# A change to a kernel

A Trainium2 kernel in raw Bass. Each change is traced through the code before it is run; then its result is given, and at the end why.

## The kernel

This version passes the check below. Parts that the changes do not touch are left out, as marked.

~~~python
from contextlib import ExitStack
import concourse.bass as bass
from concourse import mybir
ALU = mybir.AluOpType
ACT = mybir.ActivationFunctionType
AX_X = mybir.AxisListType.X
F32 = mybir.dt.float32
F32R = mybir.dt.float32r
F16 = mybir.dt.float16
F8 = mybir.dt.float8e4
P = 128
BANK = 512
T = 128
CHUNKS = 2
BT = CHUNKS * T
LN_EPS = 1e-5
NORM_EPS = 1e-6
F32_EPS = 2.0 ** -23
QKV_CLIP = 1e-5
FFN_EPS = 1e-10
MAGIC = 1.5 * 2.0 ** 23
Y_SCALE = 2.0 ** 10
FFN, QKV, PROJ = 0, 1, 2
DMA = 16
def numbered(events):
    return {event: n + 1 for n, event in enumerate(events)}
def program(nc, x, qkv_w, qkv_norm_w, proj_w, proj_norm_w, norm_w, decay, ffn_w, ffn_b, out):
    batch, seq, C = x.shape
    H = decay.shape[0]
    D = C // H
    NCB = C // P
    HALF = C // BANK
    CPH = NCB // HALF
    NB = batch * seq // BT
    NCHUNK = seq // T
    assert 2 * D == P and T == P and C == HALF * BANK and seq % BT == 0 and HALF == CHUNKS == 2
    PR = NCB
    x_rows = x.rearrange("b n c -> (b n) c")
    out_rows = out.rearrange("b n c -> (b n) c")
    with ExitStack() as ctx:
        def sb(name, shape, dt=F32):
            return ctx.enter_context(nc.sbuf_tensor(name, shape, dt))
        def ps(name, shape):
            return ctx.enter_context(nc.psum_tensor(name, shape, F32))
        def sem(name):
            return ctx.enter_context(nc.semaphore(name))
# ... lines 47 to 57 left out
        Q_OFF, K_OFF = 0, PR * BT
        V_OFF = K_OFF + PR * BT
        QL_OFF = V_OFF + CHUNKS * C
        ST_OFF = QL_OFF + 2 * C
        SM_OFF = ST_OFF + 2 * PR * P
        SQ_OFF = SM_OFF + H * T
        RAW = (SQ_OFF + 2 * PR * T) // C
# ... lines 65 to 74 left out
        sq = arena[:, SQ_OFF:RAW * C].rearrange("p (k r t) -> p k r t", k=2, r=PR)
        raw = arena[:, :].rearrange("p (n c) -> p n c", c=C)
        sq_sum = sb("sq_sum", [P, CHUNKS, 2, T])
# ... lines 78 to 85 left out
        cols = sb("cols", [P, 3, NCB])
# ... lines 87 to 99 left out
        NG = 3
        ring = ps("ring", [P, NG, BANK])
# ... lines 102 to 111 left out
        s_cols_made, s_neg, s_tables = sem("cols_made"), sem("decay_negated"), sem("tables_made")
# ... lines 113 to 121 left out
        s_y, s_yt, s_ahi, s_alo, s_bf, s_bhi, s_blo = (
            sem(n) for n in ("y_made", "y_turned", "a_hi_made", "a_lo_made", "b_full_made", "b_hi_made", "b_lo_made"))
# ... lines 124 to 128 left out
        s_sq, s_ohi, s_olo, s_sqw, s_red = (
            sem(n) for n in ("sq_made", "o_hi_made", "o_lo_made", "sq_weighted", "sq_summed"))
        s_sqt, s_gvar, s_gpow, s_gamma = sem("sq_total_ps"), sem("gamma_var"), sem("gamma_pow"), sem("gamma_made")
        s_pr, s_m, s_add = sem("proj_ps"), sem("gated"), sem("out_added")
        def chunk(i, c):
            return i * CHUNKS + c
        def is_first(g):
            return g % NCHUNK == 0
        def is_last(g):
            return g % NCHUNK == NCHUNK - 1
        def passes_on(g):
            return g - g // NCHUNK
        def takes_over(g):
            return g - (g + NCHUNK - 1) // NCHUNK
        def of_half(i, c, h):
            return chunk(i, c) * HALF + h + 1
        QKV_TILES = 3 * NCB
# ... lines 146 to 148 left out
        FREE_FROM = QL_OFF // C
# ... lines 150 to 166 left out
        N_MEAN = (NCB, QKV_TILES, NCB)
        FIRST = (0, 2 * NCB, NCB)
        CLIP = (0.0, QKV_CLIP, QKV_CLIP)
        means = [FFN, PROJ, QKV]
        tot_at = {which: n + 1 for n, which in enumerate(means)}
        INV_FFN, FFN_SCALED, INV_PROJ, INV_QKV, ALPHA = 3, 4, 7, 10, 12
        ring_uses = [("mean", FFN), ("mean", PROJ)]
        ring_uses += [("y", 0, c, h) for c in range(CHUNKS) for h in range(HALF)]
        ring_uses += [("ffn", 0, 0, 0), ("ffn", 0, 0, 1), ("mean", QKV), ("ffn", 0, 1, 0), ("ffn", 0, 1, 1)]
        ring_uses += [("qk", 0, j) for j in range(PR)] + [("v", 0, 0, 0), ("v", 0, 0, 1)]
        for i in range(NB):
            if i > 0:
                for j in range(PR):
                    ring_uses.append(("qk", i, j))
                    if j == 1:
                        ring_uses.append(("total", i - 1, 1))
                    if j in (2, 4):
                        ring_uses.append(("proj", i - 1, 1, j // 2 - 1))
                ring_uses += [("v", i, 0, 0), ("v", i, 0, 1)]
            for c in range(CHUNKS):
                if i > 0:
                    ring_uses.append(("ffn", i, c, 0))
                if not is_last(chunk(i, c)):
                    ring_uses += [("k", i, c, 0), ("k", i, c, 1)]
                if i > 0:
                    ring_uses.append(("ffn", i, c, 1))
                if c == 0:
                    for h in range(HALF):
                        ring_uses += [("y", i + 1, 0, h)] * (i + 1 < NB) + [("v", i, 1, h)]
                else:
                    ring_uses += [("y", i + 1, 1, h) for h in range(HALF) if i + 1 < NB]
                    ring_uses += [("total", i, 0), ("proj", i, 0, 0), ("proj", i, 0, 1)]
        ring_uses += [("total", NB - 1, 1), ("proj", NB - 1, 1, 0), ("proj", NB - 1, 1, 1)]
        ring_n = {use: n for n, use in enumerate(ring_uses)}
        def bank_of(*use):
            return ring_n[use] % NG
        def emptied(use):
            kind = use[0]
            if kind == "mean":
                return s_scale, {FFN: 1, PROJ: 5, QKV: 8}[use[1]]
            if kind == "y":
                return s_alo, of_half(*use[1:])
            if kind == "ffn":
                return s_z, of_half(*use[1:])
            if kind == "qk":
                return (s_q, CPH * use[1] + use[2] + 1) if use[2] < CPH else (s_k, CPH * use[1] + use[2] - CPH + 1)
            if kind == "v":
                return s_v, of_half(*use[1:])
            if kind == "k":
                return s_kl, HALF * passes_on(chunk(use[1], use[2])) + use[3] + 1
            if kind == "total":
                return s_gvar, 2 * chunk(use[1], use[2]) + 2
            return s_m, of_half(*use[1:])
        def emptied_before(*use):
            n = ring_n[use]
            return emptied(ring_uses[n - NG]) if n >= NG else None
        def over_tokens(col, n):
            return col.unsqueeze(2).to_broadcast([P, col.shape[1], n])
        def tensor_program(pe):
            def free_bank(*use):
                if (by := emptied_before(*use)) is not None:
                    pe.wait_ge(*by)
                return bank_of(*use)
            def mean(which):
                b = free_bank("mean", which)
                if which == FFN:
                    pe.wait_ge(s_ones, 5)
                pe.wait_ge(s_tot, tot_at[which])
                pe.matmul(ring[:, b, 0:1], mean_sq[:, :], wtot[:, which:which + 1],
                          start=True, stop=True).then_inc(s_tot_ps, 1)
            def turn_weights(key):
# ... lines 238 to 241 left out
                for half in range(HALF):
                    into = turn_banks[(2 * n - 2 + half) % 4]
                    if n > 2:
                        pe.wait_ge(s_wout_act if half == 0 else s_wout_dve, n - 2)
                    for j in range(CPH):
                        cb = half * CPH + j
                        ins = pe.transpose(into[:, j * P:(j + 1) * P], raw[:, slot, cb * P:(cb + 1) * P], ident[:, :])
                    ins.then_inc(s_turned, 1)
            def turn_y(i, c, half):
                pe.wait_ge(s_y, chunk(i, c) + 1)
                b = free_bank("y", i, c, half)
                for j in range(CPH):
                    cb = half * CPH + j
                    ins = pe.transpose(ring[:, b, j * P:(j + 1) * P], y[:, cb * P:(cb + 1) * P], ident[:, :])
                ins.then_inc(s_yt, 1)
            def ffn(i, c, half):
                ts = slice(c * T, (c + 1) * T)
                cs = slice(half * BANK, (half + 1) * BANK)
                if (i, c, half) == (0, 0, 0):
                    pe.wait_ge(s_wout_act, NCB)
                    pe.wait_ge(s_wout_dve, NCB)
                pe.wait_ge(s_alo, of_half(i, c, 1))
                b = free_bank("ffn", i, c, half)
                for cb in range(NCB):
                    for part in (a_hi, a_lo):
                        ins = pe.matmul(ring[:, b, :], part[:, cb, ts], ffn_q[:, cb, cs],
                                        start=(cb == 0 and part is a_hi), stop=(cb == NCB - 1 and part is a_lo))
                ins.then_inc(s_ffn, 1)
# ... lines 270 to 283 left out
            def project_v(i, c, half):
                ts = slice(c * T, (c + 1) * T)
                cs = slice(half * BANK, (half + 1) * BANK)
                if i == 0 and c == 0:
                    pe.wait_ge(s_wout_act, tile_n["qkv", 2 * NCB + (half + 1) * CPH - 1])
                    pe.wait_ge(s_wout_dve, tile_n["qkv", 2 * NCB + (half + 1) * CPH - 1])
                b = free_bank("v", i, c, half)
                for cb in range(NCB):
                    for part in (b_hi, b_lo):
                        ins = pe.matmul(ring[:, b, :], part[:, cb, ts],
                                        qkv_q[:, cb, 2 * C + half * BANK:2 * C + (half + 1) * BANK],
                                        start=(cb == 0 and part is b_hi), stop=(cb == NCB - 1 and part is b_lo))
                ins.then_inc(s_vps, 1)
# ... lines 297 to 314 left out
            def turn_k(i, c):
                for half in range(HALF):
                    b = free_bank("k", i, c, half)
                    for j in range(CPH):
                        ins = pe.transpose(ring[:, b, j * P:(j + 1) * P], k_t[:, half * CPH + j, c * T:(c + 1) * T],
                                           ident[:, :])
                    ins.then_inc(s_kt, 1)
            def update_state(i, c):
                g = chunk(i, c)
                n = passes_on(g)
                pe.wait_ge(s_kl, HALF * (n + 1))
                pe.wait_ge(s_v, of_half(i, c, 1))
                if n > 0:
                    pe.wait_ge(s_st, 2 * n)
                for r in range(PR):
                    for e in range(2):
                        hs = slice(r * P + e * D, r * P + (e + 1) * D)
                        ins = pe.matmul(kv_ps[e * D:(e + 1) * D, r, :], k_decay[:, hs], v_tok[:, c, hs],
                                        start=True, stop=True)
                ins.then_inc(s_kv, 1)
            def outputs(i, c, half):
                g = chunk(i, c)
                n = HALF * g + half
                if n >= 2:
                    pe.wait_ge(s_olo, CPH * (n - 1))
                if not is_first(g):
                    pe.wait_ge(s_ql, HALF * takes_over(g) + half + 1)
                    if half == 0:
                        pe.wait_ge(s_st, 2 * passes_on(g))
                if half == 0:
                    pe.wait_ge(s_v, of_half(i, c, 1))
                pe.wait_ge(s_scm, 2 * (n + 1))
                for j in range(CPH):
                    r = half * CPH + j
                    if not is_first(g):
                        for e in range(2):
                            pe.matmul(o_ps[e * D:(e + 1) * D, n % 2, j, :],
                                      state[:, passes_on(g) % 2, r, e * D:(e + 1) * D], q_decay[:, r, :],
                                      start=True, stop=False, skip_group_check=True)
                    for e in range(2):
                        ins = pe.matmul(o_ps[e * D:(e + 1) * D, n % 2, j, :],
                                        v_tok[:, c, r * P + e * D:r * P + (e + 1) * D],
                                        scores_m[:, half, e, j, :], start=is_first(g), stop=True,
                                        skip_group_check=True)
                ins.then_inc(s_o, 1)
            def output_scale(i, c):
                pe.wait_ge(s_red, 2 * (chunk(i, c) + 1))
                b = free_bank("total", i, c)
                for kind in range(2):
                    ins = pe.matmul(ring[:, b, kind:kind + 1], sq_sum[:, c, kind, :], mean_w[:, :],
                                    start=True, stop=True)
                ins.then_inc(s_sqt, 1)
            def project_out(i, c, half):
                cs = slice(half * BANK, (half + 1) * BANK)
                pe.wait_ge(s_olo, PR * (chunk(i, c) + 1))
                b = free_bank("proj", i, c, half)
                for cb in range(NCB):
                    for part in (o_hi, o_lo):
                        ins = pe.matmul(ring[:, b, :], part[:, c, cb, :], proj_q[:, cb, cs],
                                        start=(cb == 0 and part is o_hi), stop=(cb == NCB - 1 and part is o_lo))
                ins.then_inc(s_pr, 1)
            def attention(i, c):
                g = chunk(i, c)
                scores(i, c, 0)
                if i > 0:
                    ffn(i, c, 0)
                scores(i, c, 1)
                if not is_last(g):
                    turn_k(i, c)
                if i > 0:
                    ffn(i, c, 1)
                outputs(i, c, 0)
                outputs(i, c, 1)
                if not is_last(g):
                    update_state(i, c)
                more = i + 1 < NB
                if c == 0:
                    for half in range(HALF):
                        if more:
                            turn_y(i + 1, 0, half)
                        project_v(i, 1, half)
                else:
                    if more:
                        turn_y(i + 1, 1, 0)
                        turn_y(i + 1, 1, 1)
                    output_scale(i, 0)
                    project_out(i, 0, 0)
                    project_out(i, 0, 1)
            mean(FFN)
            for t in range(NCB):
                turn_weights(("ffn", t))
            mean(PROJ)
            for t in range(NCB):
                turn_weights(("proj", t))
                c, step = t // CPH, t % CPH
                if step in (1, 2):
                    turn_y(0, c, step - 1)
            ffn(0, 0, 0)
            ffn(0, 0, 1)
            mean(QKV)
            ffn(0, 1, 0)
            for t in range(QKV_TILES):
                turn_weights(("qkv", t))
                if t == 1:
                    ffn(0, 1, 1)
                if t % 2 and 3 <= t < 2 * NCB + 2:
                    project_qk(0, (t - 3) // 2)
            project_v(0, 0, 0)
            project_v(0, 0, 1)
            for i in range(NB):
                if i > 0:
                    for j in range(PR):
# ... lines 427 to 438 left out
        def vector_program(dve):
            def sum_rows(key):
                col = sum_col[key]
                if col % 2 == 0:
                    dve.wait_ge(s_w[slot_of[key]], loaded_at[key])
                    dve.tensor_reduce(wsum[:, col:col + 1], raw[:, slot_of[key], :], AX_X, ALU.add,
                                      apply_absolute_value=True).then_inc(s_abs_dve, 1)
            def mean(which):
                first, n, at = FIRST[which], N_MEAN[which], {FFN: 0, PROJ: 4, QKV: 7}[which]
                dve.wait_ge(s_abs_dve, (first + n) // 2)
                dve.wait_ge(s_abs_act, (first + n) // 2)
                dve.tensor_reduce(wtot[:, which:which + 1], wsum[:, first:first + n], AX_X,
                                  ALU.add).then_inc(s_tot, 1)
                scale, inv = wscale[:, 2 * which:2 * which + 1], wscale[:, 2 * which + 1:2 * which + 2]
                dve.wait_ge(s_tot_ps, tot_at[which])
                dve.tensor_scalar(scale, ring[:, bank_of("mean", which), 0:1], 1.0 / (n * P), CLIP[which],
                                  ALU.mult, ALU.max).then_inc(s_scale, 1)
                dve.wait_ge(s_scale, at + 1)
                dve.tensor_scalar(inv, scale, FFN_EPS if which == FFN else 0.0, None, ALU.add).then_inc(s_scale, 1)
                dve.wait_ge(s_scale, at + 2)
                dve.reciprocal(inv, inv).then_inc(s_scale, 1)
            def clip_weights(key):
                slot = slot_of[key]
                if slot % 2:
                    dve.wait_ge(s_round_pool, rounded_pool[key])
                else:
                    dve.wait_ge(s_round_act, rounded_act[key])
                dve.tensor_scalar(raw[:, slot, :], raw[:, slot, :], MAGIC - 1.0, MAGIC + 1.0,
                                  ALU.max, ALU.min).then_inc(s_clip, 1)
            def weights_out(key, dest):
                n = tile_n[key]
                bank = turn_banks[(2 * n - 1) % 4].rearrange("p (j t) -> p j t", j=CPH)
                dve.wait_ge(s_turned, 2 * n)
                dve.tensor_scalar(dest[:, CPH:NCB, key[1] * P:(key[1] + 1) * P], bank, -MAGIC, None, ALU.add,
                                  saturate=None if dest is proj_q else False).then_inc(s_wout_dve, 1)
            def channel_weights():
                dve.wait_ge(s_cols[0], DMA)
# ... lines 476 to 481 left out
                dve.wait_ge(s_peak, 3)
                dve.tensor_scalar(cols[:, 0, :], cols[:, 0, :], peak[:, 3:4], None, ALU.mult).then_inc(s_cols_made, 1)
                dve.wait_ge(s_cols[1], DMA)
                dve.wait_ge(s_cols[2], DMA)
                dve.scalar_tensor_tensor(out=cols[:, 2, :], in0=cols[:, 2, :], scalar=float(D) ** -0.5,
                                         in1=cols[:, 1, :], op0=ALU.mult, op1=ALU.mult).then_inc(s_cols_made, 1)
                dve.wait_ge(s_cols_made, 2)
                dve.tensor_tensor(cols[:, 1, :], cols[:, 1, :], cols[:, 1, :], ALU.mult).then_inc(s_cols_made, 1)
            def norm_stats(i, c):
                g = chunk(i, c)
                k = ln[:, (i % 2) * CHUNKS + c, :]
                src = xt[:, i % 2, c, :]
                dve.wait_ge(s_x[i % 2][c], DMA * (i // 2 + 1))
# ... lines 495 to 500 left out
                dve.wait_ge(s_stats, 2 * g + 2)
                dve.tensor_scalar(a, var, LN_EPS, None, ALU.add).then_inc(s_lnvar, 1)
                dve.wait_ge(s_lnvar, 2 * g + 1)
                dve.scalar_tensor_tensor(out=b, in0=a.to_broadcast([P, 2]), scalar=F32_EPS,
                                         in1=var.to_broadcast([P, 2]), op0=ALU.mult, op1=ALU.add).then_inc(s_lnvar, 1)
            def normalise(i, c):
                g = chunk(i, c)
                k = ln[:, (i % 2) * CHUNKS + c, :]
                dve.wait_ge(s_rho, g + 1)
                if g > 0:
                    dve.wait_ge(s_yt, HALF * g)
                dve.tensor_scalar(y[:, :], xt[:, i % 2, c, :], k[:, 12:13], k[:, 20:21],
                                  ALU.subtract, ALU.mult).then_inc(s_y, 1)
            def split_a(i, c, half):
                n = of_half(i, c, half)
                hs, ts = slice(half * CPH, (half + 1) * CPH), slice(c * T, (c + 1) * T)
                bank = ring[:, bank_of("y", i, c, half), :].rearrange("p (j t) -> p j t", j=CPH)
                dve.wait_ge(s_ahi, n)
                if n == 1:
                    dve.wait_ge(s_cols_made, 3)
                if n > 2:
                    dve.wait_ge(s_blo, n - 2)
                dve.tensor_tensor(b_full[:, half, :, :], bank, over_tokens(cols[:, 0, hs], T),
                                  ALU.mult).then_inc(s_bf, 1)
                dve.tensor_tensor(a_lo[:, hs, ts], bank, a_hi[:, hs, ts], ALU.subtract).then_inc(s_alo, 1)
            def split_b(i, c, half):
                hs, ts = slice(half * CPH, (half + 1) * CPH), slice(c * T, (c + 1) * T)
                dve.wait_ge(s_bhi, of_half(i, c, half))
                dve.tensor_tensor(b_lo[:, hs, ts], b_full[:, half, :, :], b_hi[:, hs, ts],
                                  ALU.subtract).then_inc(s_blo, 1)
            def ffn_bias(i, c, half):
                cs = slice(half * BANK, (half + 1) * BANK)
                dve.wait_ge(s_ffn, of_half(i, c, half))
                if half == 0:
                    dve.wait_ge(s_beta, chunk(i, c) + 1)
                    if i > 0:
                        dve.wait_ge(s_add, of_half(i - 1, c, 1))
                if (i, c, half) == (0, 0, 0):
                    dve.wait_ge(s_bias, DMA)
                dve.scalar_tensor_tensor(
                    out=gate[:, c, cs], in0=ring[:, bank_of("ffn", i, c, half), :],
                    scalar=ln[:, (i % 2) * CHUNKS + c, 22:23], in1=bias[:, cs],
                    op0=ALU.mult, op1=ALU.add).then_inc(s_z, 1)
            def mask_scores(i, c, half):
                n = HALF * chunk(i, c) + half
                dve.wait_ge(s_sc, n + 1)
                if n == 0:
                    dve.wait_ge(s_cut, 1)
                if n >= HALF:
                    dve.wait_ge(s_o, n - HALF + 1)
                for e in range(2):
                    dve.tensor_tensor(scores_m[:, half, e, :, :], score_ps[:, e, :, :],
                                      mask[:, e, half * CPH:(half + 1) * CPH, :], ALU.mult).then_inc(s_scm, 1)
            def decay_k(i, c):
                n = passes_on(chunk(i, c))
                heads = 2 * CPH
                for half in range(HALF):
# ... lines 558 to 562 left out
                    dve.tensor_tensor(
                        k_decay[:, half * BANK:(half + 1) * BANK].rearrange("p (h d) -> p h d", d=D),
                        ring[:, bank_of("k", i, c, half), :].rearrange("p (h d) -> p h d", d=D),
                        lam_k[:, half * heads:(half + 1) * heads].unsqueeze(2).to_broadcast([P, heads, D]),
                        ALU.mult).then_inc(s_kl, 1)
            def add_state(i, c):
                g = chunk(i, c)
                n = passes_on(g)
                dve.wait_ge(s_kv, n + 1)
                if n == 0:
                    dve.wait_ge(s_state0, 1)
                if is_first(g):
                    if g > 0:
                        dve.wait_ge(s_o, HALF * g)
                else:
                    dve.wait_ge(s_sd, 2 * (passes_on(g) - (g // NCHUNK + 1)) + 2)
                for e in range(2):
                    rows, cs = slice(e * D, (e + 1) * D), slice(e * D, (e + 1) * D)
                    to = state[rows, (n + 1) % 2, :, cs]
                    if is_first(g):
                        dve.tensor_copy(to, kv_ps[rows, :, :]).then_inc(s_st, 1)
                    else:
                        dve.tensor_tensor(to, to, kv_ps[rows, :, :], ALU.add).then_inc(s_st, 1)
            def split_o(i, c, half):
                g = chunk(i, c)
                k = HALF * g + half
                dve.wait_ge(s_ohi, CPH * (k + 1))
                for j in range(CPH):
                    r = half * CPH + j
                    dve.scalar_tensor_tensor(
                        out=o_lo[:, c, r, :], in0=o_ps[:, k % 2, j, :], scalar=cols[:, 2, r:r + 1],
                        in1=o_hi[:, c, r, :].bitcast(F32), op0=ALU.mult, op1=ALU.subtract).then_inc(s_olo, 1)
            def sum_squares(i, c):
                g = chunk(i, c)
                dve.wait_ge(s_sq, HALF * (g + 1))
                dve.tensor_tensor(sq[:, 1, :, :], sq[:, 0, :, :], over_tokens(cols[:, 1, :], T),
                                  ALU.mult).then_inc(s_sqw, 1)
                if g >= CHUNKS:
                    dve.wait_ge(s_sqt, g - CHUNKS + 1)
                for kind in range(2):
                    if kind == 1:
                        dve.wait_ge(s_sqw, g + 1)
                    dve.tensor_reduce(sq_sum[:, c, kind, :], sq[:, kind, :, :].rearrange("p r t -> p t r"),
                                      AX_X, ALU.add).then_inc(s_red, 1)
            def output_scale(i, c):
                g = chunk(i, c)
                k = og[:, c, :]
                bank = ring[:, bank_of("total", i, c), :]
                dve.wait_ge(s_sqt, g + 1)
                dve.tensor_scalar(k[:, 0:1], bank[:, 0:1], NORM_EPS, None, ALU.add).then_inc(s_gvar, 1)
                dve.wait_ge(s_gvar, 2 * g + 1)
                dve.scalar_tensor_tensor(out=k[:, 1:2], in0=k[:, 0:1], scalar=F32_EPS, in1=bank[:, 1:2],
                                         op0=ALU.mult, op1=ALU.add).then_inc(s_gvar, 1)
            def gate_out(i, c, half):
                n = of_half(i, c, half)
                cs = slice(half * BANK, (half + 1) * BANK)
                dve.wait_ge(s_pr, n)
                if half == 0:
                    dve.wait_ge(s_gamma, chunk(i, c) + 1)
                dve.wait_ge(s_gate, n)
                dve.scalar_tensor_tensor(out=gate[:, c, cs], in0=ring[:, bank_of("proj", i, c, half), :],
                                         scalar=og[:, c, 3:4], in1=gate[:, c, cs],
                                         op0=ALU.mult, op1=ALU.mult).then_inc(s_m, 1)
            def attention(i, c):
                g = chunk(i, c)
                more = i + 1 < NB
                mask_scores(i, c, 0)
                if i > 0:
                    ffn_bias(i, c, 0)
                mask_scores(i, c, 1)
                if not is_last(g):
                    decay_k(i, c)
                if more and c == 0:
                    norm_stats(i + 1, 1)
                if more and c == 1:
                    normalise(i + 1, 1)
                if i > 0:
                    ffn_bias(i, c, 1)
                split_o(i, c, 0)
                split_o(i, c, 1)
                if not is_last(g):
                    add_state(i, c)
                if more:
                    split_a(i + 1, c, 0)
                    if c == 0:
                        split_b(i + 1, c, 0)
                        split_a(i + 1, c, 1)
                    else:
                        split_a(i + 1, c, 1)
                        split_b(i + 1, c, 0)
                    split_b(i + 1, c, 1)
                if c == 0:
                    sum_squares(i, c)
                else:
                    output_scale(i, 0)
                    gate_out(i, 0, 0)
                    gate_out(i, 0, 1)
            dve.memset(mean_w[:, :], 1.0 / C).then_inc(s_ones, 1)
            dve.memset(halves[:, 0:2], -0.5).then_inc(s_ones, 1)
            dve.memset(halves[:, 2:3], 0.5).then_inc(s_ones, 1)
            dve.memset(halves[:, 3:4], -0.5).then_inc(s_ones, 1)
            dve.memset(mean_sq[:, :], 1.0 / C).then_inc(s_ones, 1)
            for t in range(NCB):
                sum_rows(("ffn", t))
            mean(FFN)
            dve.wait_ge(s_scale, INV_FFN)
            dve.tensor_scalar(wscale[:, 6:7], wscale[:, 0:1], 1.0 / Y_SCALE, None, ALU.mult).then_inc(s_scale, 1)
            channel_weights()
            clip_weights(("ffn", 0))
            clip_weights(("ffn", 1))
            for t in range(NCB):
# ... lines 674 to 676 left out
                if t >= 2:
                    sum_rows(("proj", t - 2))
            sum_rows(("proj", NCB - 2))
            sum_rows(("proj", NCB - 1))
            mean(PROJ)
            clip_weights(("proj", 0))
            clip_weights(("proj", 1))
            for t in range(NCB):
# ... lines 685 to 703 left out
            dve.wait_ge(s_scale, INV_QKV)
            dve.tensor_tensor(wscale[:, 8:9], wscale[:, 2:3], peak[:, 2:3], ALU.mult).then_inc(s_scale, 1)
            dve.wait_ge(s_scale, INV_QKV + 1)
            dve.tensor_scalar(wscale[:, 7:8], wscale[:, 8:9], 1.0 / Y_SCALE, None, ALU.mult).then_inc(s_scale, 1)
            ffn_bias(0, 1, 0)
            clip_weights(("qkv", 0))
            clip_weights(("qkv", 1))
            for t in range(QKV_TILES):
                if t + 2 < QKV_TILES:
                    clip_weights(("qkv", t + 2))
                weights_out(("qkv", t), qkv_q)
                if t == 1:
                    dve.wait_ge(s_iota, 3)
                    dve.tensor_scalar(diff, diff, 0.0, None, ALU.max).then_inc(s_neg, 1)
                    dve.wait_ge(s_stok, DMA)
                    dve.tensor_scalar(s_tok[:, :], s_tok[:, :], -1.0, None, ALU.mult).then_inc(s_neg, 1)
                    dve.wait_ge(s_spair[0], DMA)
                    dve.wait_ge(s_spair[1], DMA)
                    dve.tensor_scalar(s_pair[:, :], s_pair[:, :], -1.0, None, ALU.mult).then_inc(s_neg, 1)
                    ffn_bias(0, 1, 1)
            for i in range(NB):
                if i > 0:
                    sum_squares(i - 1, 1)
                    output_scale(i - 1, 1)
                    gate_out(i - 1, 1, 0)
                    gate_out(i - 1, 1, 1)
                if i + 1 < NB:
                    norm_stats(i + 1, 0)
                    normalise(i + 1, 0)
                attention(i, 0)
                attention(i, 1)
            sum_squares(NB - 1, 1)
            output_scale(NB - 1, 1)
            gate_out(NB - 1, 1, 0)
            gate_out(NB - 1, 1, 1)
        def scalar_program(act):
            def sum_rows(key):
                col = sum_col[key]
                if col % 2:
                    act.wait_ge(s_w[slot_of[key]], loaded_at[key])
                    if col > 1:
                        act.wait_ge(s_abs_act, col // 2)
                    act.activation(junk, raw[:, slot_of[key], :], ACT.Abs,
                                   accum_out=wsum[:, col:col + 1]).then_inc(s_abs_act, 1)
            def round_weights(key, which):
                slot = slot_of[key]
                if slot % 2 == 0:
                    act.wait_ge(s_scale, {FFN: INV_FFN, PROJ: INV_PROJ, QKV: INV_QKV}[which])
                    act.wait_ge(s_w[slot], loaded_at[key])
                    act.activation(raw[:, slot, :], raw[:, slot, :], ACT.Copy,
                                   scale=wscale[:, 2 * which + 1:2 * which + 2], bias=MAGIC).then_inc(s_round_act, 1)
            def weights_out(key, dest):
                n = tile_n[key]
                bank = turn_banks[(2 * n - 2) % 4].rearrange("p (j t) -> p j t", j=CPH)
                act.wait_ge(s_turned, 2 * n - 1)
                act.activation(dest[:, 0:CPH, key[1] * P:(key[1] + 1) * P], bank, ACT.Copy, bias=-MAGIC,
                               saturate=None if dest is proj_q else False).then_inc(s_wout_act, 1)
            def high_a(i, c, half):
                hs, ts = slice(half * CPH, (half + 1) * CPH), slice(c * T, (c + 1) * T)
                bank = ring[:, bank_of("y", i, c, half), :].rearrange("p (j t) -> p j t", j=CPH)
                act.wait_ge(s_yt, of_half(i, c, half))
                if i > 0:
                    act.wait_ge(s_ffn, of_half(i - 1, c, 1))
                act.activation(a_hi[:, hs, ts], bank, ACT.Copy).then_inc(s_ahi, 1)
            def high_b(i, c, half):
                hs, ts = slice(half * CPH, (half + 1) * CPH), slice(c * T, (c + 1) * T)
                act.wait_ge(s_bf, of_half(i, c, half))
                if i > 0:
                    act.wait_ge(s_vps, of_half(i - 1, c, 1))
                act.activation(b_hi[:, hs, ts], b_full[:, half, :, :], ACT.Copy).then_inc(s_bhi, 1)
            def silu(i, c, half):
                n = of_half(i, c, half)
                cs = slice(half * BANK, (half + 1) * BANK)
                act.wait_ge(s_z, n)
                act.activation(gate[:, c, cs], gate[:, c, cs], ACT.Silu).then_inc(s_gate, 1)
            def qk_out(i, j):
# ... lines 780 to 786 left out
                if j < CPH:
                    r = 2 * j
                    if i == 0:
                        act.wait_ge(s_turned, 2 * tile_n["qkv", (Q_OFF + r * BT) // C])
                    elif j == 0:
                        act.wait_ge(s_ql, HALF * takes_over(chunk(i, 0)))
                    act.activation(q_t[:, r:r + 2, :], bank, ACT.Copy, scale=wscale[:, 7:8]).then_inc(s_q, 1)
                else:
                    r = 2 * j - PR
                    if i == 0:
                        act.wait_ge(s_turned, 2 * tile_n["qkv", (K_OFF + r * BT) // C])
                    elif j == CPH:
                        act.wait_ge(s_kt, HALF * passes_on(chunk(i, 0)))
                    act.activation(k_t[:, r:r + 2, :], bank, ACT.Copy, scale=wscale[:, 7:8]).then_inc(s_k, 1)
            def v_out(i, c, half):
                act.wait_ge(s_vps, of_half(i, c, half))
                if i == 0 and half == 0:
                    act.wait_ge(s_turned, 2 * len(turned_order))
                if i > 0 and half == 0:
                    act.wait_ge(s_o, HALF * (chunk(i - 1, c) + 1))
                act.activation(v_tok[:, c, half * BANK:(half + 1) * BANK], ring[:, bank_of("v", i, c, half), :],
                               ACT.Copy, scale=wscale[:, 7:8]).then_inc(s_v, 1)
            def take_o(i, c, half):
                g = chunk(i, c)
                k = HALF * g + half
                o = o_ps[:, k % 2, :, :]
                act.wait_ge(s_o, k + 1)
                if half == 0 and g > 0:
                    act.wait_ge(s_red, 2 * g)
                act.activation(sq[:, 0, half * CPH:(half + 1) * CPH, :], o, ACT.Square,
                               scale=float(D) ** -0.5).then_inc(s_sq, 1)
                if k == 0:
                    act.wait_ge(s_cols_made, 3)
                if i > 0 and half == 0:
                    act.wait_ge(s_pr, of_half(i - 1, c, 1))
                for j in range(CPH):
                    r = half * CPH + j
                    act.activation(o_hi[:, c, r, :], o[:, j, :], ACT.Copy,
                                   scale=cols[:, 2, r:r + 1]).then_inc(s_ohi, 1)
            def attention(i, c):
                more = i + 1 < NB
                if i > 0:
                    silu(i, c, 0)
                    silu(i, c, 1)
                take_o(i, c, 0)
                take_o(i, c, 1)
                if c == 0:
                    for half in range(HALF):
                        if more:
                            high_a(i + 1, 0, half)
                            high_b(i + 1, 0, half)
                        v_out(i, 1, half)
                elif more:
                    high_a(i + 1, 1, 0)
                    high_a(i + 1, 1, 1)
                    high_b(i + 1, 1, 0)
                    high_b(i + 1, 1, 1)
            for n, w in enumerate((qkv_norm_w, norm_w, proj_norm_w)):
                act.dma_start(cols[:, n, :], w.rearrange("(a p) -> p a", p=P),
                              allow_slow_non_contiguous=True).then_inc(s_cols[n], DMA)
            act.dma_start(bias[:, :], ffn_b.partition_broadcast(P)).then_inc(s_bias, DMA)
            act.dma_start(s_tok[:, :], decay.partition_broadcast(P)).then_inc(s_stok, DMA)
            by_side = decay.rearrange("(r e) -> e r", e=2)
            for e in range(2):
                act.dma_start(s_pair[e * D:(e + 1) * D, :], by_side[e].partition_broadcast(D),
                              allow_slow_non_contiguous=True).then_inc(s_spair[e], DMA)
            for t in range(NCB):
                sum_rows(("ffn", t))
            round_weights(("ffn", 0), FFN)
            round_weights(("ffn", 1), FFN)
            for t in range(NCB):
# ... lines 858 to 860 left out
                if t >= 2:
                    sum_rows(("proj", t - 2))
            sum_rows(("proj", NCB - 2))
            sum_rows(("proj", NCB - 1))
            round_weights(("proj", 0), PROJ)
            round_weights(("proj", 1), PROJ)
            for t in range(NCB):
                if t + 2 < NCB:
# ... lines 869 to 911 left out
        def gpsimd_program(pool):
            def round_weights(key, which):
                slot = slot_of[key]
                if slot % 2:
                    pool.wait_ge(s_scale, {FFN: INV_FFN, PROJ: INV_PROJ, QKV: INV_QKV}[which])
                    pool.wait_ge(s_w[slot], loaded_at[key])
                    pool.tensor_scalar(raw[:, slot, :], raw[:, slot, :], wscale[:, 2 * which + 1:2 * which + 2], MAGIC,
                                       ALU.mult, ALU.add).then_inc(s_round_pool, 1)
            def norm_scale(i, c):
                g = chunk(i, c)
# ... lines 922 to 926 left out
                pool.wait_ge(s_rms, g + 1)
                pool.tensor_scalar(k[:, 20:21], k[:, 18:19], Y_SCALE, None, ALU.mult).then_inc(s_rho, 1)
                pool.tensor_tensor(k[:, 21:22], k[:, 17:18], k[:, 19:20], ALU.mult).then_inc(s_amp, 1)
                if g == 0:
                    pool.wait_ge(s_scale, FFN_SCALED)
                pool.wait_ge(s_amp, g + 1)
                pool.tensor_tensor(k[:, 22:23], k[:, 21:22], wscale[:, 6:7], ALU.mult).then_inc(s_beta, 1)
            def decay_q(i, c, half):
                g = chunk(i, c)
                if is_first(g):
                    return
                n = takes_over(g)
                hs = slice(half * CPH, (half + 1) * CPH)
                pool.wait_ge(s_q, CPH * i + 2 * (half + 1))
                if n == 0 and half == 0:
                    pool.wait_ge(s_tables, 2 + 3 * PR)
                if n > 0:
                    pool.wait_ge(s_o, HALF * (g - 1) + half + 1)
                pool.tensor_tensor(q_decay[:, hs, :], q_t[:, hs, c * T:(c + 1) * T], lam_q[:, hs, :],
                                   ALU.mult).then_inc(s_ql, 1)
            def decay_state(i, c):
                g = chunk(i, c)
                n = passes_on(g)
                if i + 1 < NB:
                    pool.wait_ge(s_beta, chunk(i + 1, c) + 1)
                pool.wait_ge(s_st, 2 * n)
                pool.wait_ge(s_o, HALF * g)
                for e in range(2):
                    rows, cs = slice(e * D, (e + 1) * D), slice(e * D, (e + 1) * D)
                    pool.tensor_tensor(state[rows, (n + 1) % 2, :, cs], state[rows, n % 2, :, cs],
                                       lam_T[rows, :].unsqueeze(2).to_broadcast([D, PR, D]), ALU.mult).then_inc(s_sd, 1)
                    pool.wait_ge(s_sd, 2 * (n - g // NCHUNK - 1) + e + 1)
            def output_scale(i, c):
                g = chunk(i, c)
                k = og[:, c, :]
                pool.wait_ge(s_gvar, 2 * g + 2)
                if g >= CHUNKS:
                    pool.wait_ge(s_m, of_half(i - 1, c, 1))
                pool.tensor_tensor(k[:, 2:3], k[:, 1:2], halves[:, 3:4], ALU.pow).then_inc(s_gpow, 1)
                pool.wait_ge(s_gpow, g + 1)
                pool.tensor_tensor(k[:, 3:4], k[:, 2:3], wscale[:, 4:5], ALU.mult).then_inc(s_gamma, 1)
            def add_out(i, c, half):
                cs = slice(half * BANK, (half + 1) * BANK)
                o = xt[:, i % 2, c, cs]
                pool.wait_ge(s_m, of_half(i, c, half))
                pool.tensor_tensor(o, o, gate[:, c, cs], ALU.add).then_inc(s_add, 1)
            def attention(i, c):
                g = chunk(i, c)
                more = i + 1 < NB
                if not is_first(g) and not is_last(g):
                    decay_state(i, c)
                if c == 0:
                    if more:
                        norm_scale(i + 1, 1)
                    decay_q(i, 1, 0)
                    decay_q(i, 1, 1)
                else:
                    output_scale(i, 0)
                    add_out(i, 0, 0)
                    add_out(i, 0, 1)
            pool.memset(ident[:, :], 0.0).then_inc(s_ident, 1)
            pool.wait_ge(s_ident, 1)
            pool.affine_select(out=ident[:, :], in_=ident[:, :], compare_op=ALU.not_equal, fill=1.0, base=0,
                               pattern=[[-1, P]], channel_multiplier=1).then_inc(s_ident, 1)
            pool.iota(diff, pattern=[[1, T]], base=0, channel_multiplier=-1,
                      allow_small_or_imprecise_dtypes=True).then_inc(s_iota, 1)
            pool.iota(t_row, pattern=[[1, T]], base=0, channel_multiplier=0,
                      allow_small_or_imprecise_dtypes=True).then_inc(s_iota, 1)
            pool.iota(to_end[:, :], pattern=[[1, 1]], base=T, channel_multiplier=-1,
                      allow_small_or_imprecise_dtypes=True).then_inc(s_iota, 1)
            pool.wait_ge(s_peak, 1)
            pool.partition_all_reduce(peak[:, 1:2], peak[:, 0:1], P, bass.bass_isa.ReduceOp.max).then_inc(s_peak_all, 1)
            for t in range(NCB):
                round_weights(("ffn", t), FFN)
            round_weights(("proj", 0), PROJ)
            round_weights(("proj", 1), PROJ)
            for t in range(NCB):
                if t + 2 < NCB:
                    round_weights(("proj", t + 2), PROJ)
                if t % CPH == 0:
                    norm_scale(0, t // CPH)
# ... lines 1008 to 1032 left out
        def sync_program(sync):
            def load_weights(kind, t, slot):
                last = before_in_slot[kind, t]
                if last is not None and last[0] == "sum":
                    col = sum_col[last]
                    sync.wait_ge(s_abs_act if col % 2 else s_abs_dve, col // 2 + 1)
                elif last is not None:
                    sync.wait_ge(s_turned, 2 * tile_n[last])
                w = {"ffn": ffn_w, "proj": proj_w, "sum": qkv_w, "qkv": qkv_w}[kind]
                sync.dma_start(raw[:, slot, :], w[t * P:(t + 1) * P, :]).then_inc(s_w[slot], DMA)
            def load_x(i, c):
                row = (i * CHUNKS + c) * T
                if i >= 2:
                    sync.wait_ge(s_out[i % 2][c], DMA * (i // 2))
                sync.dma_start(xt[:, i % 2, c, :], x_rows[row:row + T, :]).then_inc(s_x[i % 2][c], DMA)
            def store(i, c):
                row = (i * CHUNKS + c) * T
                sync.wait_ge(s_add, of_half(i, c, 1))
                sync.dma_start(out_rows[row:row + T, :], xt[:, i % 2, c, :]).then_inc(s_out[i % 2][c], DMA)
                if i + 2 < NB:
                    load_x(i + 2, c)
# ... lines 1054 to 1069 left out
            for k in range(2):
                for c in range(CHUNKS):
                    sync.wait_ge(s_out[k][c], DMA * (NB // 2))
        tensor_program(nc.tensor)
        vector_program(nc.vector)
# ... lines 1075 to 1077 left out
_INS = ["L0_attn_x", "L0_attn_qkv_w", "L0_attn_qkv_norm_w", "L0_attn_proj_w", "L0_attn_proj_norm_w",
        "L0_attn_norm_w", "L0_attn_s", "L0_ffn_weight", "L0_ffn_bias"]
def kernel(**inputs):
# ... lines 1081 to 1085 left out
    for name in _INS:
        a = np.ascontiguousarray(inputs[name])
        arrays[f"in_{name}"] = a
        args.append(nc.dram_tensor(f"in_{name}", a.shape, mybir.dt.from_np(a.dtype), kind="ExternalInput").ap())
    shape = arrays["in_L0_attn_x"].shape
    args.append(nc.dram_tensor("out_0", shape, F32, kind="ExternalOutput").ap())
# ... lines 1092 to 1095 left out
~~~

## The check

Each version is built for the chip and then run in the instruction-level simulator with its race detector on. The run must end, and the outputs must be finite and agree with the reference within bounds. A version can fail by a data race, a semaphore race, a deadlock, NaN or inf, wrong values, a read of memory that it has not written, or a refusal by the build. The simulator fills memory that was never written with NaN and refuses most reads of bytes that still belong to an earlier tile. The race detector takes semaphore waits and drains, with what follows from them, as order. Queue order serves between TensorE's matmuls and transposes, except in the row-tile case below; on another engine it does not order a compute instruction's write after an earlier compute instruction's read, whatever the distance. It also counts as data races, when nothing orders them, two engines on one PSUM bank and 32-partition quadrant, reads included; two matmuls from different row tiles of one tiling mode into one bank and quadrant; and two Pool instructions in which different Q7 cores both read or both write the same 16 partitions, the cores being counted from each operand's start partition. A wait on an engine's compute instruction covers its earlier compute instructions. Most reads of SBUF or PSUM bytes last written under another tensor's name are refused, padding included.

## Change 1, to the kernel above

~~~diff
--- before.py
+++ after.py
@@ -194,8 +194,9 @@
                     for h in range(HALF):
                         ring_uses += [("y", i + 1, 0, h)] * (i + 1 < NB) + [("v", i, 1, h)]
                 else:
+                    ring_uses.append(("total", i, 0))
                     ring_uses += [("y", i + 1, 1, h) for h in range(HALF) if i + 1 < NB]
-                    ring_uses += [("total", i, 0), ("proj", i, 0, 0), ("proj", i, 0, 1)]
+                    ring_uses += [("proj", i, 0, 0), ("proj", i, 0, 1)]
         ring_uses += [("total", NB - 1, 1), ("proj", NB - 1, 1, 0), ("proj", NB - 1, 1, 1)]
         ring_n = {use: n for n, use in enumerate(ring_uses)}
         def bank_of(*use):
@@ -358,7 +359,7 @@
                                         skip_group_check=True)
                 ins.then_inc(s_o, 1)
             def output_scale(i, c):
-                pe.wait_ge(s_red, 2 * (chunk(i, c) + 1))
+                pe.wait_ge(s_red, chunk(i, c) + 1)
                 b = free_bank("total", i, c)
                 for kind in range(2):
                     ins = pe.matmul(ring[:, b, kind:kind + 1], sq_sum[:, c, kind, :], mean_w[:, :],
@@ -383,21 +384,22 @@
                     turn_k(i, c)
                 if i > 0:
                     ffn(i, c, 1)
+                more = i + 1 < NB
+                if c == 1:
+                    output_scale(i, 0)
+                    if more:
+                        turn_y(i + 1, 1, 0)
+                        turn_y(i + 1, 1, 1)
                 outputs(i, c, 0)
                 outputs(i, c, 1)
                 if not is_last(g):
                     update_state(i, c)
-                more = i + 1 < NB
                 if c == 0:
                     for half in range(HALF):
                         if more:
                             turn_y(i + 1, 0, half)
                         project_v(i, 1, half)
                 else:
-                    if more:
-                        turn_y(i + 1, 1, 0)
-                        turn_y(i + 1, 1, 1)
-                    output_scale(i, 0)
                     project_out(i, 0, 0)
                     project_out(i, 0, 1)
             mean(FFN)
@@ -515,13 +517,14 @@
                 n = of_half(i, c, half)
                 hs, ts = slice(half * CPH, (half + 1) * CPH), slice(c * T, (c + 1) * T)
                 bank = ring[:, bank_of("y", i, c, half), :].rearrange("p (j t) -> p j t", j=CPH)
-                dve.wait_ge(s_ahi, n)
+                dve.wait_ge(s_yt, n)
                 if n == 1:
                     dve.wait_ge(s_cols_made, 3)
                 if n > 2:
                     dve.wait_ge(s_blo, n - 2)
                 dve.tensor_tensor(b_full[:, half, :, :], bank, over_tokens(cols[:, 0, hs], T),
                                   ALU.mult).then_inc(s_bf, 1)
+                dve.wait_ge(s_ahi, n)
                 dve.tensor_tensor(a_lo[:, hs, ts], bank, a_hi[:, hs, ts], ALU.subtract).then_inc(s_alo, 1)
             def split_b(i, c, half):
                 hs, ts = slice(half * CPH, (half + 1) * CPH), slice(c * T, (c + 1) * T)
@@ -592,18 +595,6 @@
                     dve.scalar_tensor_tensor(
                         out=o_lo[:, c, r, :], in0=o_ps[:, k % 2, j, :], scalar=cols[:, 2, r:r + 1],
                         in1=o_hi[:, c, r, :].bitcast(F32), op0=ALU.mult, op1=ALU.subtract).then_inc(s_olo, 1)
-            def sum_squares(i, c):
-                g = chunk(i, c)
-                dve.wait_ge(s_sq, HALF * (g + 1))
-                dve.tensor_tensor(sq[:, 1, :, :], sq[:, 0, :, :], over_tokens(cols[:, 1, :], T),
-                                  ALU.mult).then_inc(s_sqw, 1)
-                if g >= CHUNKS:
-                    dve.wait_ge(s_sqt, g - CHUNKS + 1)
-                for kind in range(2):
-                    if kind == 1:
-                        dve.wait_ge(s_sqw, g + 1)
-                    dve.tensor_reduce(sq_sum[:, c, kind, :], sq[:, kind, :, :].rearrange("p r t -> p t r"),
-                                      AX_X, ALU.add).then_inc(s_red, 1)
             def output_scale(i, c):
                 g = chunk(i, c)
                 k = og[:, c, :]
@@ -638,23 +629,24 @@
                     normalise(i + 1, 1)
                 if i > 0:
                     ffn_bias(i, c, 1)
+                if c == 1:
+                    output_scale(i, 0)
+                    if more:
+                        split_a(i + 1, 1, 0)
+                        split_a(i + 1, 1, 1)
+                        split_b(i + 1, 1, 0)
+                        split_b(i + 1, 1, 1)
                 split_o(i, c, 0)
                 split_o(i, c, 1)
                 if not is_last(g):
                     add_state(i, c)
-                if more:
-                    split_a(i + 1, c, 0)
-                    if c == 0:
-                        split_b(i + 1, c, 0)
-                        split_a(i + 1, c, 1)
-                    else:
-                        split_a(i + 1, c, 1)
-                        split_b(i + 1, c, 0)
-                    split_b(i + 1, c, 1)
                 if c == 0:
-                    sum_squares(i, c)
+                    if more:
+                        split_a(i + 1, 0, 0)
+                        split_b(i + 1, 0, 0)
+                        split_a(i + 1, 0, 1)
+                        split_b(i + 1, 0, 1)
                 else:
-                    output_scale(i, 0)
                     gate_out(i, 0, 0)
                     gate_out(i, 0, 1)
             dve.memset(mean_w[:, :], 1.0 / C).then_inc(s_ones, 1)
@@ -723,7 +715,6 @@
                     ffn_bias(0, 1, 1)
             for i in range(NB):
                 if i > 0:
-                    sum_squares(i - 1, 1)
                     output_scale(i - 1, 1)
                     gate_out(i - 1, 1, 0)
                     gate_out(i - 1, 1, 1)
@@ -732,7 +723,6 @@
                     normalise(i + 1, 0)
                 attention(i, 0)
                 attention(i, 1)
-            sum_squares(NB - 1, 1)
             output_scale(NB - 1, 1)
             gate_out(NB - 1, 1, 0)
             gate_out(NB - 1, 1, 1)
@@ -812,7 +802,7 @@
                 o = o_ps[:, k % 2, :, :]
                 act.wait_ge(s_o, k + 1)
                 if half == 0 and g > 0:
-                    act.wait_ge(s_red, 2 * g)
+                    act.wait_ge(s_red, g)
                 act.activation(sq[:, 0, half * CPH:(half + 1) * CPH, :], o, ACT.Square,
                                scale=float(D) ** -0.5).then_inc(s_sq, 1)
                 if k == 0:
@@ -828,6 +818,11 @@
                 if i > 0:
                     silu(i, c, 0)
                     silu(i, c, 1)
+                if c == 1 and more:
+                    high_a(i + 1, 1, 0)
+                    high_a(i + 1, 1, 1)
+                    high_b(i + 1, 1, 0)
+                    high_b(i + 1, 1, 1)
                 take_o(i, c, 0)
                 take_o(i, c, 1)
                 if c == 0:
@@ -836,11 +831,6 @@
                             high_a(i + 1, 0, half)
                             high_b(i + 1, 0, half)
                         v_out(i, 1, half)
-                elif more:
-                    high_a(i + 1, 1, 0)
-                    high_a(i + 1, 1, 1)
-                    high_b(i + 1, 1, 0)
-                    high_b(i + 1, 1, 1)
             for n, w in enumerate((qkv_norm_w, norm_w, proj_norm_w)):
                 act.dma_start(cols[:, n, :], w.rearrange("(a p) -> p a", p=P),
                               allow_slow_non_contiguous=True).then_inc(s_cols[n], DMA)
@@ -956,6 +946,21 @@
                     pool.tensor_tensor(state[rows, (n + 1) % 2, :, cs], state[rows, n % 2, :, cs],
                                        lam_T[rows, :].unsqueeze(2).to_broadcast([D, PR, D]), ALU.mult).then_inc(s_sd, 1)
                     pool.wait_ge(s_sd, 2 * (n - g // NCHUNK - 1) + e + 1)
+            def sum_squares(i, c):
+                g = chunk(i, c)
+                pool.wait_ge(s_sq, HALF * (g + 1))
+                if g == 0:
+                    pool.wait_ge(s_cols_made, 3)
+                pool.tensor_tensor(sq[:, 1, :, :], sq[:, 0, :, :], over_tokens(cols[:, 1, :], T),
+                                   ALU.mult).then_inc(s_sqw, 1)
+                for step, n in enumerate((PR // 2, PR // 4)):
+                    pool.wait_ge(s_sqw, 3 * g + step + 1)
+                    pool.tensor_tensor(sq[:, :, 0:n, :], sq[:, :, 0:n, :], sq[:, :, n:2 * n, :],
+                                       ALU.add).then_inc(s_sqw, 1)
+                if g >= CHUNKS:
+                    pool.wait_ge(s_sqt, g - CHUNKS + 1)
+                pool.wait_ge(s_sqw, 3 * (g + 1))
+                pool.tensor_tensor(sq_sum[:, c, :, :], sq[:, :, 0, :], sq[:, :, 1, :], ALU.add).then_inc(s_red, 1)
             def output_scale(i, c):
                 g = chunk(i, c)
                 k = og[:, c, :]
@@ -981,7 +986,9 @@
                     decay_q(i, 1, 0)
                     decay_q(i, 1, 1)
                 else:
+                    sum_squares(i, 0)
                     output_scale(i, 0)
+                    sum_squares(i, 1)
                     add_out(i, 0, 0)
                     add_out(i, 0, 1)
             pool.memset(ident[:, :], 0.0).then_inc(s_ident, 1)
~~~

### Trace

1. The diff, hunk by hunk.
- `ring_uses`: `("total", i, 0)` moves ahead of the two `("y", i + 1, 1, h)` entries; banks of `ring` shift.
- TensorE `output_scale`: `s_red` threshold becomes `chunk + 1`.
- TensorE `attention`: for `c == 1`, `output_scale(i, 0)` and `turn_y(i + 1, 1, ·)` move ahead of `outputs`.
- VectorE `split_a`: the `b_full` multiply waits on `s_yt`; the `s_ahi` wait moves down to the `a_lo` subtract. Touches the "y" bank of `ring`.
- VectorE `sum_squares` is removed, with its waits on `s_sq`, `s_sqt`, `s_sqw`.
- VectorE `attention`: for `c == 1`, `output_scale(i, 0)`, `split_a`, `split_b` move ahead of `split_o`.
- Two hunks drop the calls `sum_squares(i - 1, 1)` and `sum_squares(NB - 1, 1)`.
- ScalarE `take_o`: `s_red` threshold becomes `g`.
- ScalarE `attention`, two hunks: `high_a`, `high_b` for `(i + 1, 1)` move ahead of `take_o`.
- GpSimd gains `sum_squares`: `sq`, `cols`, `sq_sum`; `s_sq`, `s_cols_made`, `s_sqw`, `s_sqt`, `s_red`.
- GpSimd `attention`, `c == 1`: calls `sum_squares(i, 0)` and `sum_squares(i, 1)`.

2. Sizes. `C == HALF * BANK` gives C = 1024, NCB = PR = 8, CPH = 4, D = 64. `NB` and `NCHUNK` come from inputs that are not printed.

3. Legality of the new GpSimd operands. `sq` is a view of `arena`, the tensor behind `raw`, which `round_weights` on GpSimd already writes; `sq_sum` and `cols` come from `sb`. None is in PSUM. Every operand starts at partition 0 with 128 partitions, so each Q7 core stays on its own 16. `sq[:, :, 0:n, :]` has three free dimensions. The dtype of `arena` is in lines left out.

4. The tree sum. With PR = 8 the steps are n = 4, then n = 2, then rows 0 and 1 into `sq_sum[:, c, :, :]`, shape [128, 2, 128] on all three operands. All eight rows are summed for both kinds. `s_sqw` gets 3 per chunk: for g = 0 the waits are 1, 2, 3; for g = 1 they are 4, 5, 6; for g = 5 they are 16, 17, 18. The wait for `3g + 1` puts the multiply's read of `sq[:, 0]` before the in-place add. `sq[:, 1]` is written by the multiply and `sq[:, 0]` by `take_o`, both halves covered by `s_sq >= 2(g + 1)`. The counts agree.

5. `s_red` now gets one increment per chunk. TensorE waits for `g + 1`, ScalarE's `take_o(g, 0)` for `g`, meaning chunk `g - 1` is summed before `sq[:, 0]` is overwritten. The multiply of chunk g rewrites `sq[:, 1]`, last read by the final add of `g - 1`; it waits on `s_sq`, raised by a Square that waited on `s_red >= g`, so that pair is ordered through ScalarE. `sq_sum[:, c]` is guarded by `s_sqt >= g - 1`.

6. Ring order for `c == 1`, in the fullest case: the list gives ffn 0, k, k, ffn 1, total, y, y, proj, proj. TensorE issues `ffn`, `turn_k`, `ffn`, `output_scale`, `turn_y` twice, then `project_out` twice. The orders match. `emptied` for "y" stays `s_alo`, raised by VectorE's last read, which waits on `s_ahi`.

7. Can the new order deadlock? TensorE `output_scale(0, 0)` needs `s_red >= 1`. GpSimd `sum_squares(0, 0)` sits in `attention(0, 1)` behind `decay_state(0, 1)`, which needs `s_st >= 2`, `s_o >= 2` and `s_beta >= chunk(1, 1) + 1 = 4`. `s_o` and `s_st` come from chunk 0 work, `s_beta` from `norm_scale(1, 1)` earlier on GpSimd after VectorE's `norm_stats(1, 1)`. All precede TensorE's wait. `turn_y(1, 1, 0)` needs `s_y >= 4` from `normalise(1, 1)`, which precedes `output_scale(0, 0)` on VectorE and needs `s_yt >= 6`, given in `attention(0, 0)`. For i > 0 and a chunk that is not last, `turn_y(i + 1, 1, 0)` waits three uses back on `s_kl` of k half 1, from `decay_k`, and `turn_y(i + 1, 1, 1)` on `s_z` from `ffn_bias(i, 1, 1)`; both come before `split_a` on VectorE. ScalarE `high_b` needs `s_bf` from `split_a`, which needs `s_yt` only. `outputs(i, 1, ·)` needs `s_ql` from `decay_q(i, 1, ·)`, issued in GpSimd `attention(i, 0)`. `sum_squares(i, 1)` needs `take_o(i, 1, 1)`, reachable after `high_b`; `gate_out(i, 0, 0)` needs `s_gamma` from `output_scale(i, 0)`, ahead of it on GpSimd. No cycle turns up in the printed lines; the GpSimd main loop and part of `decay_k` are left out.

8. Earlier overwrite of `a_hi`, `a_lo`, `b_hi`, `b_lo` for chunk 1. `high_a(i + 1, 1, h)` waits `s_ffn >= of_half(i, 1, 1)` and `high_b` waits `s_vps >= of_half(i, 1, 1)`; the low parts follow through `s_ahi` and `s_bhi`. `b_full` keeps `s_blo >= n - 2`. Those lines order the rewrites.

9. The "y" bank in `split_a`. ScalarE `high_a`: `act.wait_ge(s_yt, of_half(i, c, half))`, then `act.activation(a_hi[...], bank, ACT.Copy).then_inc(s_ahi, 1)`, reading all 128 partitions of `ring[:, bank_of("y", i, c, half), :]`. VectorE now: `dve.wait_ge(s_yt, n)`, then `dve.tensor_tensor(b_full[...], bank, ...)`, reading the same bank. Before the change `dve.wait_ge(s_ahi, n)` put that read after ScalarE's. Does anything else order them? Take `("y", 0, 0, 0)`: `ring_n` = 2, bank 2, n = 1. VectorE waits `s_yt >= 1` and `s_cols_made >= 3`; neither comes from ScalarE's copy. The prologue calls lie in lines left out, so a printed case follows.

10. Printed case, `(i + 1, 0, 0)` with i = 0, n = 5. VectorE waits `s_yt >= 5` and `s_blo >= 3`. Its earlier waits on ScalarE include `s_ohi >= 8` in `split_o(0, 0, 1)`, raised by `take_o(0, 0, 1)`, which precedes `high_a(1, 0, 0)` on ScalarE and so does not cover it. `s_yt >= 5` comes from `turn_y`, whose `free_bank` refers to uses three back. In the other direction `high_a(1, 0, 0)` waits `s_yt >= 5` and `s_ffn >= 4`, nothing raised by this multiply; `s_bf` is awaited only by `high_b`, after `high_a`. For `(1, 1, 0)`, n = 7, both engines are again released by `s_yt >= 7`. The two reads are unordered.

11. The Trainium skill, PSUM — Partial Sum Buffer, states that a ScalarE read and a VectorE read on one bank and quadrant collide, and that colliding readers mostly get wrong data. The check counts such a pair as a data race, reads included. The later `dve.wait_ge(s_ahi, n)` guards only the `a_lo` subtract.

12. Weighing. The counts on `s_red` and `s_sqw`, the ring order and the wait graph hold on the printed lines, and the new GpSimd operands are in SBUF. The one fault found is the missing order between `high_a`'s read and the `b_full` multiply's read of the same "y" bank. It is absent on every schedule and recurs at each `split_a`, probably first in the prologue, well ahead of the new GpSimd code. A build refusal of the GpSimd operands would come earlier but has no support in the printed lines. The forecast is a data race, a PSUM bank conflict between ScalarE and VectorE.

Verdict before the run: it fails with a data race (chance of passing: 3 in 100).

### Result

The version failed with a data race.

~~~text
PsumBankConflict: PSUM bank conflict (core 0): DVE READ(ring) and the earlier Activation READ(ring) both use PSUM bank 2, partitions 0-31, and nothing orders them: the earlier instruction is Activation instruction #33 and engine DVE is only synchronized with Activation instructions through #29.
Prior Instruction I-13843 : ACT Activation wait:S[y_turned]>=1 out=[dt.float16@a_hi_set:[[2048, 128], [256, 4], [1, 128]]] in=[dt.float32@ring_set+1024:[[1536, 128], [1, 512]], 0, 1, 0] func=ActivationFunctionType.Copy  update:S[a_hi_made]++1
Current Instruction I-11426 : DVE TensorTensor wait:S[cols_made]>=3 out=[dt.float32@b_full_set:[[1024, 128], [1, 512]]] in=[dt.float32@ring_set+1024:[[1536, 128], [1, 512]], dt.float32@cols_set:[[24, 128], [1, 4], [0, 128]]] op=AluOpType.mult  update:S[b_full_made]++1
~~~

## Trying a fix

Step 9 found this fault: bank 2 is `("y", 0, 0, 0)`, Activation #33 is the `high_a` copy, and VectorE, synchronized only through #29, runs the `b_full` multiply after `s_cols_made >= 3`. The repair restores the `s_ahi` wait before that multiply; it serves every `split_a` call.

~~~diff
--- before.py
+++ after.py
@@ -518,5 +518,5 @@
                 hs, ts = slice(half * CPH, (half + 1) * CPH), slice(c * T, (c + 1) * T)
                 bank = ring[:, bank_of("y", i, c, half), :].rearrange("p (j t) -> p j t", j=CPH)
-                dve.wait_ge(s_yt, n)
+                dve.wait_ge(s_ahi, n)
                 if n == 1:
                     dve.wait_ge(s_cols_made, 3)
@@ -525,5 +525,4 @@
                 dve.tensor_tensor(b_full[:, half, :, :], bank, over_tokens(cols[:, 0, hs], T),
                                   ALU.mult).then_inc(s_bf, 1)
-                dve.wait_ge(s_ahi, n)
                 dve.tensor_tensor(a_lo[:, hs, ts], bank, a_hi[:, hs, ts], ALU.subtract).then_inc(s_alo, 1)
             def split_b(i, c, half):
~~~

`s_ahi >= n` puts both VectorE reads after `high_a`'s read, and `high_a` has itself waited on `s_yt`. No cycle arises: both `high_a(i + 1, 1, h)` calls precede `high_b` and `take_o` on ScalarE and need nothing from `split_a`. The moved `output_scale` and the GpSimd `sum_squares` keep consistent counts. The remaining risk is a fault there, or in left-out loop lines, that the early stop hid; it looks small. Chance of passing: 88 in 100.

The patched version passed the check.

The run confirms that the restored wait cures the fault and that no hidden second fault shows (not run on a chip). The patch gives up only the multiply's start ahead of the ScalarE copy. The passing run tests the moved calls and the GpSimd sum together, so no hunk is proven alone. The forecast's "need nothing from `split_a`" holds only for the `split_a` calls of the same chunk. `high_a(i + 1, 1, h)` waits on `s_ffn`, and the earlier `ffn` waits on `s_alo`. Its `s_yt` also comes after `project_v(i, 1, 1)` on TensorE, whose bank three uses back is `("y", i + 1, 0, 0)`, emptied by `split_a(i + 1, 0, 0)`. Those calls all come earlier on VectorE, so no cycle follows.

## Why change 1 failed

The deciding rule is in the check: two engines on one PSUM bank and quadrant race, reads included. The Trainium skill, PSUM — Partial Sum Buffer, agrees, so a chip would be harmed too when the reads overlap (not run). Before the change, `dve.wait_ge(s_ahi, n)` ahead of the multiply kept both VectorE reads behind the ScalarE copy.

The trace in hindsight. Steps 9 and 10 decided it, and step 9's numbers hold. The message settles the doubt about the left-out prologue calls: the conflict arises at the first "y" use. It also shows that the build accepted the GpSimd operands. The patched version keeps the code of steps 3 to 8 apart from the wait in `split_a`, and that code passed in the simulator.

Step 12 says the missing order "is absent on every schedule"; the true fact is that the order is absent, so the fault is present. Step 10 gives the `s_ffn` wait of `high_a(1, 0, 0)` as 4; it is `of_half(0, 0, 1)`, which is 2. Step 7 says that `split_a` "needs `s_yt` only"; for n > 2 the multiply also waits on `s_blo >= n - 2`. None of these slips touches the race. Step 7 rested partly on left-out lines of the GpSimd loop and `decay_k`, step 3 on `arena`'s unprinted dtype.

To carry over. When a wait is moved down or swapped for the producer's semaphore in code where two engines access one PSUM bank and quadrant, reads included, check that the old wait was not also keeping the two accesses apart. Two readers on different engines released by the same TensorE increment are unordered on that bank and quadrant unless something else orders them.
